# A change to a kernel

A Trainium2 kernel in raw Bass. Each change is traced through the code before it is run; then its result is given, and at the end why.

## The inputs

From the reference program:

~~~python
kernel_name = 'mk_macaron_d1_jaxref_r4_38c966'
~~~

The reference program's inputs, by name, type and shape:

~~~text
L0_attn_x: float32 [4, 512, 512]
L0_attn_w_in: float32 [2560, 512]
L0_attn_w_out: float32 [512, 512]
L0_ffn_switch_w: float32 [8, 262144]
L0_ffn_switch_b: float32 [8]
L0_ffn_w1: float32 [8, 32, 32]
L0_ffn_b1: float32 [8, 32]
L0_ffn_w2: float32 [8, 32, 32]
L0_ffn_b2: float32 [8, 32]
L0_ffn_w3: float32 [512, 512]
L0_ffn_b3: float32 [512]
~~~

## The kernel

This version passes the check below. Parts that the changes do not touch are left out, as marked.

~~~python
from contextlib import ExitStack
import concourse.bass as bass
from concourse import mybir
P = 128
ALU = mybir.AluOpType
ACT = mybir.ActivationFunctionType
AX = mybir.AxisListType
F32 = mybir.dt.float32
F32R = mybir.dt.float32r
BF16 = mybir.dt.bfloat16
B, S, D = 4, 512, 512
NT = S // P
KC = D // P
E, TOPK = 8, 2
HD = 32
HPC = P // HD
CHUNK = 64
ROLES = 5
GUARD = 1e-6
LN_EPS = 1e-5
RMS_EPS = 1.1920928955078125e-07
# ... lines 22 to 27 stand in the diff
class Steps:
    def __init__(self, eng, sem):
        self.eng, self.sem, self.base, self.n = eng, sem, 0, 0
    def mark(self, ins):
        self.n += 1
        ins.then_inc(self.sem, 1)
        return self.base + self.n
    def wait(self, value):
        self.eng.wait_ge(self.sem, value)
    def do(self, ins):
        self.wait(self.mark(ins))
def macaron_kernel(nc, x, w_in, w_out, switch_w, switch_b, w1, b1, w2, b2, w3, b3, out):
    x2_dram = nc.dram_tensor("x2_dram", (B, S, D), F32).ap()
    with ExitStack() as ctx:
        def sb(name, shape, dt=F32, into=ctx):
            return into.enter_context(nc.sbuf_tensor(name, shape, dt))
        def sem(name):
            return ctx.enter_context(nc.semaphore(name))
        with ExitStack() as region:
            route_w = sb("route_w", [P, NT, D // HD, E, HD], into=region)
        with ExitStack() as region:
            z_hi1 = sb("z_hi1", [P, KC, S], F32R, into=region)
            z_lo1 = sb("z_lo1", [P, KC, S], F32R, into=region)
            xa1 = sb("xa1", [P, NT, D], into=region)
            xt1 = sb("xt1", [P, KC, S], into=region)
            xt_hi1 = sb("xt_hi1", [P, KC, S], F32R, into=region)
            xt_lo1 = sb("xt_lo1", [P, KC, S], F32R, into=region)
            hf1 = sb("hf1", [P, TOPK, S], into=region)
            h_hi1 = sb("h_hi1", [P, TOPK, S], F32R, into=region)
            h_lo1 = sb("h_lo1", [P, TOPK, S], F32R, into=region)
# ... lines 58 to 68 left out
        with ExitStack() as region:
            xnr = sb("xnr", [P, NT * D], into=region)
        z_lo = sb("z_lo", [P, KC, S], F32R)
        with ExitStack() as region:
            xh = sb("xh", [P, KC, S], F32R, into=region)
# ... lines 74 to 80 stand in the diff
            kt = sb("kt", [P, S], into=region)
            vt = sb("vt", [P, S], into=region)
            rs_wide = sb("rs_wide", [P, NT, HPC, HD], into=region)
        xt = sb("xt", [P, KC, S])
        xt_hi = sb("xt_hi", [P, 2, S], F32R)
        xt_lo = sb("xt_lo", [P, 2, S], F32R)
        hf = sb("hf", [P, TOPK, S])
        h_hi = sb("h_hi", [P, TOPK, S], F32R)
        h_lo = sb("h_lo", [P, TOPK, S], F32R)
        z_hi = sb("z_hi", [P, KC, S], F32R)
        with ExitStack() as region:
            raw = sb("raw", [P, 3, ROLES * KC * P], into=region)
# ... lines 93 to 104 stand in the diff
        qt = sb("qt", [P, S])
        q_sq = sb("q_sq", [P, S])
        yt = sb("yt", [P, S])
        x1p = sb("x1p", [P, NT, D])
        ident = sb("ident", [P, P])
        ones = sb("ones", [P, P])
# ... lines 111 to 120 stand in the diff
        mv = sb("mv", [P, B, NT, 2])
        rstd = sb("rstd", [P, B, NT])
        mv1 = sb("mv1", [P, NT, 2])
        rstd1 = sb("rstd1", [P, NT])
        neg_half = sb("neg_half", [P, NT * HPC])
        ms = sb("ms", [P, NT * HPC])
        rs = sb("rs", [P, NT * HPC])
# ... lines 128 to 130 left out
        part = sb("part", [P, E])
        lmix = sb("lmix", [P, B, E])
        lg = sb("lg", [P, B, E])
        lg2 = sb("lg2", [P, B, E])
        probs = sb("probs", [P, B, E])
        eq = sb("eq", [P, B, E])
        rank = sb("rank", [P, E])
# ... lines 138 to 148 stand in the diff
        def is_late(f):
            return isinstance(f, int) and f >= B
        def ffn_set(f):
            return (late1 if f % 2 else late0) if is_late(f) else ffn0
        def xt_slot(f, c):
            return c if is_late(f) else c % 2
# ... lines 155 to 158 left out
        def hid_set(f, c):
            return hid1 if is_late(f) and c % 2 else hid0
        banks = [ctx.enter_context(nc.psum_tensor(f"bank{i}", [P, 512], F32)) for i in range(8)]
        in_bank = banks[0:4]
        t_bank = banks[4:6]
        o_bank = banks[6:8]
        s_small = sem("s_small")
        s_xr = [sem(f"s_xr{i}") for i in range(2)]
        SW_PARTS = [1, 1, 4, 4]
        s_sw = [[sem(f"s_sw{t}_{i}") for i in range(parts)] for t, parts in enumerate(SW_PARTS)]
# ... lines 169 to 174 left out
        s_pc = sem("s_pc")
# ... lines 176 to 178 left out
        s_wlo = sem("s_wlo")
        s_wlp = sem("s_wlp")
# ... lines 181 to 188 left out
        s_sel = [sem("s_sel1"), sem("s_sel2")]
# ... lines 190 to 194 left out
        s_h = sem("s_h")
        s_gelu = sem("s_gelu")
        s_hh = sem("s_hh")
        s_hl = sem("s_hl")
        s_ob = sem("s_ob")
        s_obf = sem("s_obf")
# ... lines 201 to 209 left out
        s_in = sem("s_in")
        s_ina = sem("s_ina")
        s_u = sem("s_u")
        s_sq = sem("s_sq")
# ... lines 214 to 220 left out
        s_gv = sem("s_gv")
        s_w = sem("s_w")
        s_y = sem("s_y")
        s_yh = sem("s_yh")
# ... lines 225 to 230 stand in the diff
        last_base = row_base + (B - 1) * len(ROW)
        late_base = last_base + NT
        def bank_of(job, name=None):
            return {"A2": t_bank[0], "last A2": t_bank[0], "last A3": t_bank[1]}.get(name, o_bank[job % 2])
# ... lines 235 to 240 left out
        def job_late(f, name):
            n, r = int(name[1]), f - B
            if name[0] == "O":
                return late_base + (n if r == 0 else KC + 8 * (r - 1) + 2 * n + 1)
            return late_base + KC + (8 * r + 2 * n if r < B - 1 else 8 * (B - 1) + n)
        EVENTS = [(0, t, 0, B) for t in range(NT)]
        EVENTS += [(1, 0, 0, B - 1), (1, 1, 0, B - 1), (1, 0, B - 1, B), (1, 1, B - 1, B),
                   (1, 2, 0, B - 1), (1, 2, B - 1, B), (1, 3, 0, B - 1), (1, 3, B - 1, B)]
        def event(phase, t, whole):
            return 1 + max(n for n, (p, u, lo, hi) in enumerate(EVENTS) if (p, u) == (phase, t)
                           and (whole or lo == 0))
        def mm3(pe, res, a_hi, a_lo, b_hi, b_lo, start, stop):
            pe.matmul(res, a_hi, b_hi, start=start, stop=False)
            pe.matmul(res, a_hi, b_lo, start=False, stop=False)
            return pe.matmul(res, a_lo, b_hi, start=False, stop=stop)
        block = ctx.enter_context(nc.Block())
        @block.sync
        def _(sp):
            def row_of(src, f):
                return src[f].rearrange("(t p) d -> p t d", p=P)
            def chunk_load(src, t, rows):
                dst = xa if t % 2 == 0 else x1p
                sp.dma_start(dst[:, 0:rows], src[0:rows, t * P:(t + 1) * P, :].rearrange("b p d -> p b d")
                             ).then_inc(s_xr[t % 2], 16)
            def weight_load(t):
                n = E * D // SW_PARTS[t]
                src = switch_w[:, t].rearrange("p d e c -> p (d e c)")
                dst = route_w[:, t].rearrange("p d e c -> p (d e c)")
# ... lines 269 to 277 stand in the diff
                chunk_load(x, t, B)
                weight_load(t)
            for t in range(2, NT):
                sp.wait_ge(s_rn, event(0, t - 2, True))
# ... lines 282 to 285 left out
            sp.wait_ge(s_rn, event(0, 2, True))
            sp.dma_start(xa[:], row_of(x, 0)).then_inc(s_xa, 16)
            sp.dma_start(raw[:, 0, 0:KC * D].rearrange("p (k n) -> p k n", k=KC), w3).then_inc(s_raw[0], 16)
            sp.dma_start(raw[:, 1, 0:KC * D].rearrange("p (k n) -> p k n", k=KC), w_out).then_inc(s_raw[1], 16)
            sp.wait_ge(s_rn, event(0, 3, True))
            sp.dma_start(raw[:, 2, :], w_in[0]).then_inc(s_raw[2], 16)
            for g, split, n in ((1, s_wlp, 1), (2, s_wlp, 2), (3, s_wlo, 1)):
                sp.wait_ge(split, n)
                sp.dma_start(raw[:, (g + 2) % 3, :], w_in[g]).then_inc(s_raw[2 + g], 16)
            def store_x2(b, t, src, job):
                sp.wait_ge(s_obf, job + 1)
                sp.dma_start(x2_dram[b, t * P:(t + 1) * P, :], src[:, t, :]).then_inc(s_x2, 16)
            with sp.Fori(0, B - 1) as b:
                sp.wait_ge(s_obf, b * len(ROW) + row_base)
                sp.dma_start(xa[:], row_of(x, b + 1)).then_inc(s_xa, 16)
                for t in range(NT):
                    store_x2(b, t, x1p, job_row(b, f"A{t}"))
            sp.wait_ge(s_x2, 16 * NT * (B - 1))
            sp.wait_ge(s_obf, last_base)
            chunk_load(x2_dram, 0, B - 1)
            chunk_load(x2_dram, 1, B - 1)
            sp.wait_ge(s_rn, event(1, 0, False))
            chunk_load(x2_dram, 2, B - 1)
            sp.wait_ge(s_rn, event(1, 1, False))
            chunk_load(x2_dram, 3, B - 1)
            sp.wait_ge(s_in, IN_JOBS * B)
            for t in range(NT - 1):
                weight_load(t)
            sp.wait_ge(s_y, KC * B)
# ... lines 315 to 317 left out
            sp.wait_ge(s_rn, event(1, 2, False))
            sp.dma_start(xa[:], row_of(x2_dram, 0)).then_inc(s_xa, 16)
            sp.wait_ge(s_rm, 2 * NT)
            sp.dma_start(xa1[:], row_of(x2_dram, 1)).then_inc(s_xa1, 16)
            sp.dma_start(x1p[:], row_of(x2_dram, 2)).then_inc(s_xa2, 16)
            for f in range(B, 2 * B):
                for t in range(NT):
                    sp.wait_ge(s_obf, job_late(f, f"W{t}") + 1)
                    sp.dma_start(out[f - B, t * P:(t + 1) * P, :], x1[:, t, :]).then_inc(s_out[t], 16)
                if f == B:
                    sp.wait_ge(s_x2, 16 * NT * B)
                    sp.dma_start(xa[:], row_of(x2_dram, B - 1)).then_inc(s_xa, 16)
            for t in range(NT):
                sp.wait_ge(s_out[t], 16 * B)
        @block.tensor
        def _(pe):
            def route(phase):
                if phase == 1:
                    pe.wait_ge(s_obf, last_base + 1)
                for t in range(NT):
                    pe.wait_ge(s_rn, event(phase, t, True))
                    xn = xnw if t % 2 == 0 else xnr
                    for d in range(D // HD):
                        if d % (D // HD // SW_PARTS[t]) == 0:
                            pe.wait_ge(s_sw[t][d // (D // HD // SW_PARTS[t])], 16 * (phase + 1))
                        mm = pe.matmul(o_bank[0][:, 0:E * HD], xn[:, d * P:(d + 1) * P],
                                       route_w[:, t, d],
                                       start=(t == 0 and d == 0), stop=(t == NT - 1 and d == D // HD - 1))
                    mm.then_inc(s_rm, 1)
            def logits(phase):
                if phase == 1:
                    pe.wait_ge(s_obf, last_base + 2)
                pe.wait_ge(s_mix, phase + 1)
                pe.matmul(o_bank[1][:, 0:B * E], ones[:], lmix[:].rearrange("p b e -> p (b e)"),
# ... lines 352 to 364 left out
                tp.then_inc(s_t1, 1)
            def hidden(f, c, after_row, after_ffn):
                use = ffn_set(f)
                if c == 0:
# ... lines 369 to 376 stand in the diff
                        pe.wait_ge(s_ina, IN_JOBS * after_row + 17 + j)
                        if j == 2:
# ... lines 379 to 386 stand in the diff
                use = ffn_set(f)
                if c == 0:
                    pe.wait_ge(s_sel[1], f + 1)
# ... lines 390 to 399 stand in the diff
                for k in chunks:
                    chunk_wait(k)
                    mm = mm3(pe, bank[:], a_hi[:, k, tok], a_lo[:, k, tok], w_hi[:, k, :], w_lo[:, k, :],
                             k == 0, k == KC - 1)
                if chunks[-1] == KC - 1:
                    mm.then_inc(s_ob, 1)
            def w3_tile(f, t, job, bank):
                use = ffn_set(f)
# ... lines 408 to 412 left out
                project(t, bank, use["z_hi"], use["z_lo"], w3_hi, w3_lo, chunk_wait=z_ready)
            def out_tile(b, t, bank, chunks=range(KC)):
# ... lines 415 to 417 left out
                project(t, bank, y_hi, y_lo, wo_hi, wo_lo, chunks)
            def t2(b, t):
                if t == 0:
                    pe.wait_ge(s_gelu, H_JOBS * (b + 1))
                pe.wait_ge(s_xn1, NT * b + t + 1)
                for c in range(KC):
                    tp = pe.transpose(in_bank[t][:, c * P:(c + 1) * P],
                                      xnw[:, t * D + c * P:t * D + (c + 1) * P], ident[:])
                tp.then_inc(s_t2, 1)
            def in_part(b, first):
                for c in range(KC):
                    if first:
                        pe.wait_ge(s_whi, 3 + c)
                        if c < 3:
                            pe.wait_ge(s_wlo, (1, 3, 2)[c])
                        else:
                            pe.wait_ge(s_wlp, 3)
                    for r in range(ROLES):
                        j = ROLES * c + r
                        bank = in_bank[j % 4]
# ... lines 438 to 441 left out
                        if j == 0:
                            pe.wait_ge(s_t2h, NT * (b + 1))
                            for k in range(KC):
                                pe.matmul(bank[:], win_hi[:, c, r, k, :], xh[:, k, :], start=(k == 0), stop=False)
# ... lines 446 to 453 left out
                        for k in range(KC):
                            mm = pe.matmul(bank[:], win_lo[:, c, r, k, :], xbf[:, k, :], start=False,
                                           stop=(k == KC - 1))
                        mm.then_inc(s_in, 1)
                        if r == JOB_A:
# ... lines 459 to 461 left out
                            for t in range(NT):
                                mm = pe.matmul(t_bank[0][:, t * HPC:(t + 1) * HPC], q_sq[:, t * P:(t + 1) * P],
                                               head_of[:], start=True, stop=True)
                            mm.then_inc(s_ms, 1)
                        if r == (JOB_V if c == KC - 1 else JOB_G):
# ... lines 467 to 469 left out
                            for t in range(NT):
                                mm = pe.transpose(t_bank[1][:, t * P:(t + 1) * P],
                                                  rs_wide[:, t].rearrange("p j c -> p (j c)"), ident[:])
                            mm.then_inc(s_rst, 1)
            def row_end(b):
                f = b + 1
                def do(name, chunks=range(KC)):
                    job, n = job_row(b, name), int(name[1])
                    bank = bank_of(row_base + ROW.index(name), name)
                    if name[0] == "O":
                        experts_out(f, n, job, bank)
                    elif name[0] == "W":
                        w3_tile(f, n, job, bank)
                    else:
                        if chunks[0] == 0 and bank in o_bank:
                            bank_free(job)
                        out_tile(b, n, bank, chunks)
# ... lines 487 to 511 left out
            pe.wait_ge(s_pc, 1)
# ... lines 513 to 525 left out
            pe.wait_ge(s_wlp, 1)
# ... lines 527 to 548 left out
            pe.wait_ge(s_obf, late_base)
# ... lines 550 to 575 left out
        def _(act):
            def load_table(func):
                act.activation(table_out[:], two[:], func)
            def route_exp(phase):
                act.wait_ge(s_sh, phase + 1)
                act.activation(probs[:], lg[:], ACT.Exp).then_inc(s_exp, 1)
            def t1_out(f, c):
                use = ffn_set(f)
                act.wait_ge(s_t1, KC * f + c + 1)
                if is_late(f) and f > B + 1:
                    if c == 0:
                        act.wait_ge(s_zl, KC * (f - 1))
                        act.wait_ge(s_h, H_JOBS * (f - 1))
                elif c == 0 and not (isinstance(f, int) and f in (0, B + 1)):
                    act.wait_ge(s_zl, KC * f)
# ... lines 591 to 603 stand in the diff
                    act.wait_ge(s_ob, read_job + 1)
                for k in range(TOPK):
                    act.wait_ge(s_gelu, H_JOBS * f + TOPK * c + k + 1)
                    act.activation(hi[:, k, :], src[:, k, :], ACT.Copy).then_inc(s_hh, 1)
            def z_out(f, c, job):
                act.wait_ge(s_obf, job + 1)
                if is_late(f) and f >= B + 2 and c == 0:
                    act.wait_ge(s_ob, job_late(f - 2, "W3") + 1)
                use = ffn_set(f)
                act.activation(use["z_hi"][:, c, :], use["xt"][:, c, :], ACT.Copy).then_inc(s_zh, 1)
# ... lines 614 to 627 left out
            def t2_out(b):
                for t in range(NT):
                    act.wait_ge(s_t2, NT * b + t + 1)
                    src = in_bank[t][:].rearrange("p (c s) -> p c s", c=KC)
                    cols = slice(t * P, (t + 1) * P)
# ... lines 633 to 637 left out
            def group(b, c):
                def bank(r):
                    act.wait_ge(s_in, IN_JOBS * b + ROLES * c + r + 1)
                    return in_bank[(ROLES * c + r) % 4][:]
                src = bank(JOB_Q)
# ... lines 643 to 649 left out
                act.activation(decay[:], src, ACT.Sigmoid, bias=two[:]).then_inc(s_ina, 1)
# ... lines 651 to 653 left out
                act.activation(ms[:], t_bank[0][:, 0:NT * HPC], ACT.Identity, scale=1.0 / HD,
                               bias=rms_eps[:]).then_inc(s_mse, 1)
# ... lines 656 to 667 left out
            def split_hi(i, dst, src):
                act.wait_ge(s_raw[i], 16)
                act.activation(dst, src, ACT.Copy).then_inc(s_whi, 1)
# ... lines 671 to 680 left out
            act.wait_ge(s_small, 16 * 6)
            act.activation(b3_half[:], b3_half[:], ACT.Copy, scale=0.5).then_inc(s_b3, 1)
            act.wait_ge(s_pc, 1)
# ... lines 684 to 688 left out
            act.wait_ge(s_wlo, 2)
            act.wait_ge(s_wlp, 3)
# ... lines 691 to 721 left out
        def _(pool):
            own = Steps(pool, s_po)
            for ap, value in ((ident, 0.0), (diag, 0.0), (head_of, 1.0), (neg_half, -0.5), (two, 2.0), (ones, 1.0),
                              (rms_eps, RMS_EPS)):
                own.mark(pool.memset(ap[:], value))
            for e in range(E):
                own.mark(pool.memset(rank[:, e:e + 1], float(E - e)))
            own.wait(own.n)
            own.mark(pool.affine_select(out=ident[:], in_=ident[:], compare_op=ALU.not_equal, fill=1.0, base=0,
                                        pattern=[[-1, P]], channel_multiplier=1))
            for j in range(HPC):
                own.do(pool.affine_select(out=diag[:], in_=diag[:], compare_op=ALU.not_equal, fill=1.0,
# ... lines 734 to 741 stand in the diff
                pool.tensor_tensor(rstd[:, lo:hi, t], mv[:, lo:hi, t, 1], neg_half[:, 0:hi - lo],
                                   ALU.pow).then_inc(s_rp, 1)
            def xt_split(f, c):
                pool.wait_ge(s_t1e, KC * f + c + 1)
                if c >= 2 and not is_late(f):
                    pool.wait_ge(s_h, H_JOBS * f + TOPK * (c - 1))
                use, slot = ffn_set(f), xt_slot(f, c)
                pool.tensor_tensor(use["xt_lo"][:, slot, :], use["xt"][:, c, :], use["xt_hi"][:, slot, :],
                                   ALU.subtract).then_inc(s_xtl, 1)
            def z_split(f, c):
                use = ffn_set(f)
                pool.wait_ge(s_zh, KC * f + c + 1)
                pool.tensor_tensor(use["z_lo"][:, c, :], use["xt"][:, c, :], use["z_hi"][:, c, :],
                                   ALU.subtract).then_inc(s_zl, 1)
            def residual_bias(f, t):
                ap = ffn_input(f)[0][:, t, :]
                pool.wait_ge(s_xn, NT * f + t + 1)
                pool.tensor_tensor(ap, ap, b3_half[:], ALU.add).then_inc(s_xb, 1)
# ... lines 760 to 764 left out
            def group(b, c):
# ... lines 766 to 772 left out
                pool.tensor_tensor(rs_wide[:].rearrange("p t j c -> p (t j) c"),
                                   rs[:].unsqueeze(2).to_broadcast([P, NT * HPC, HD]),
                                   ones[:, 0:1].unsqueeze(2).to_broadcast([P, NT * HPC, HD]),
                                   ALU.mult).then_inc(s_rsw, 1)
                pool.wait_ge(s_ina, IN_JOBS * b + ROLES * c + JOB_G + 1)
                pool.tensor_tensor(gv[:], gt[:], vt[:], ALU.mult).then_inc(s_gv, 1)
                pool.wait_ge(s_gv, KC * b + c + 1)
                pool.tensor_tensor(vt[:], vt[:], gv[:], ALU.subtract).then_inc(s_w, 1)
            def split_lo(i, dst, src, hi):
                pool.wait_ge(s_whi, i + 1)
                pool.tensor_tensor(dst, src, hi, ALU.subtract).then_inc(s_wlp, 1)
# ... lines 784 to 801 left out
            with pool.Fori(0, B - 1) as b:
# ... lines 803 to 809 left out
                residual_bias(b + 1, 2)
                xt_split(b + 1, 2)
                xt_split(b + 1, 3)
                residual_bias(b + 1, 3)
# ... lines 814 to 819 stand in the diff
                    route_rstd(NT + c - 1)
            for n in range(NT + 2, len(EVENTS)):
                route_rstd(n)
            for c in range(KC):
                xt_split(B, c)
            for f in range(B, 2 * B):
                for c in range(KC):
                    z_split(f, c)
                    residual_bias(f, c)
                    if f + 1 < 2 * B and c in (1, 2):
# ... lines 830 to 832 left out
        def _(ve):
            own = Steps(ve, s_ve)
            def route_event(n):
                phase, t, lo, hi = EVENTS[n]
                slot = xa if t % 2 == 0 else x1p
                xn = xnw if t % 2 == 0 else xnr
                if lo == 0:
                    ve.wait_ge(s_xr[t % 2], 16 * (2 * phase + t // 2 + 1))
                def src(b):
                    return x1[:, t, :] if lo > 0 else slot[:, b, :]
                for b in range(lo, hi):
                    m = own.mark(ve.bn_stats(stats[:, b, :], src(b)))
                own.wait(m)
                for b in range(lo, hi):
                    m = own.mark(ve.bn_aggr(mv[:, b, t, :], stats[:, b, :]))
                own.wait(m)
                ve.tensor_scalar(mv[:, lo:hi, t, 1], mv[:, lo:hi, t, 1], LN_EPS, None, ALU.add).then_inc(s_rv, 1)
                ve.wait_ge(s_rp, n + 1)
                if t >= 2:
                    ve.wait_ge(s_rm, NT * phase + t - 1)
                for b in range(lo, hi):
                    dst = xn[:].rearrange("p (d b c) -> p d b c", b=B, c=HD)[:, :, b, :]
                    ins = ve.tensor_scalar(dst, src(b).rearrange("p (d c) -> p d c", c=HD),
                                           mv[:, b, t, 0:1], rstd[:, b, t:t + 1], ALU.subtract, ALU.mult)
                ins.then_inc(s_rn, 1)
            def choose(phase):
                def over_e(ap):
                    return ap.unsqueeze(2).to_broadcast([P, B, E])
                ve.wait_ge(s_rm, NT * (phase + 1))
                acc = o_bank[0][:, 0:E * HD].rearrange("p (e c) -> p e c", e=E)
                scratch = prod[:].rearrange("p k f e -> p (k f e)")[:, 0:E * HD].rearrange("p (e c) -> p e c", e=E)
                own.do(ve.tensor_tensor(scratch, acc, diag[:].unsqueeze(1).to_broadcast([P, E, HD]), ALU.mult))
                own.do(ve.tensor_reduce(part[:], scratch, AX.X, ALU.add))
                ve.tensor_tensor(lmix[:], part[:].unsqueeze(1).to_broadcast([P, B, E]), over_e(head_of[:]),
                                 ALU.mult).then_inc(s_mix, 1)
                ve.wait_ge(s_lg, phase + 1)
                own.do(ve.tensor_tensor(lg[:], o_bank[1][:, 0:B * E].rearrange("p (b e) -> p b e", b=B),
                                        sw_bias[:].unsqueeze(1).to_broadcast([P, B, E]), ALU.add))
                rank_b = rank[:].unsqueeze(1).to_broadcast([P, B, E])
                for k, of in enumerate((lg, lg2)):
                    own.do(ve.tensor_reduce(red[:], of[:], AX.X, ALU.max))
                    ins = ve.tensor_tensor(of[:], of[:], over_e(red[:]), ALU.subtract)
                    if k == 0:
                        ins.then_inc(s_sh, 1)
                        ve.wait_ge(s_sh, phase + 1)
                    else:
                        own.do(ins)
                    own.do(ve.scalar_tensor_tensor(out=eq[:], in0=of[:], scalar=0.0, in1=rank_b,
                                                   op0=ALU.is_equal, op1=ALU.mult))
                    own.do(ve.tensor_reduce(red[:], eq[:], AX.X, ALU.max))
                    own.do(ve.tensor_tensor(pick[:, :, k, :], eq[:], over_e(red[:]), ALU.is_equal))
# ... lines 884 to 918 stand in the diff
                ve.wait_ge(*loaded)
                for t in range(NT):
                    ve.tensor_scalar(xnw[:, t * D:(t + 1) * D], src[:, t, :], mv[:, bass.ds(row, 1), t, 0],
                                     rstd[:, bass.ds(row, 1), t], ALU.subtract, ALU.mult).then_inc(s_xn, 1)
            def split_hidden(f, c, read_job):
                src, hi, lo = hid_set(f, c)
                for k in range(TOPK):
                    ve.wait_ge(s_gelu, H_JOBS * f + TOPK * c + k + 1)
                    if k == 0 and read_job is not None:
                        ve.wait_ge(s_ob, read_job + 1)
                    own.do(ve.tensor_copy(hi[:, k, :], src[:, k, :]))
                    ve.tensor_tensor(lo[:, k, :], src[:, k, :], hi[:, k, :], ALU.subtract).then_inc(s_hl, 1)
            def hidden_lo(f, c):
                src, hi, lo = hid_set(f, c)
# ... lines 933 to 942 stand in the diff
                ve.wait_ge(s_ob, job + 1)
                ve.tensor_tensor(x1[:, t, :], bank[:], ffn_input(f)[0][:, t, :],
                                 ALU.add).then_inc(s_obf, 1)
            def norm1(f, t):
                ve.wait_ge(s_p1, NT * f + t + 1)
                ve.tensor_scalar(xnw[:, t * D:(t + 1) * D], x1[:, t, :], mv1[:, t, 0:1], rstd1[:, t:t + 1],
                                 ALU.subtract, ALU.mult).then_inc(s_xn1, 1)
            def w3_norm(f, t, job, bank):
                w3_add(f, t, job, bank)
                ve.wait_ge(s_obf, job + 1)
                m = own.mark(ve.bn_stats(stats[:, t, :], x1[:, t, :]))
                own.wait(m)
# ... lines 955 to 958 left out
                own.do(ve.bn_aggr(mv1[:, t, :], stats[:, t, :]))
                ve.tensor_scalar(mv1[:, t, 1:2], mv1[:, t, 1:2], LN_EPS, None, ALU.add).then_inc(s_v1, 1)
# ... lines 961 to 965 left out
            def out_add(t, job, bank, src, dst):
                ve.wait_ge(s_ob, job + 1)
                ve.tensor_tensor(dst[:, t, :], src[:, t, :], bank[:], ALU.add).then_inc(s_obf, 1)
            def t2_lo(b, t):
                ve.wait_ge(s_t2a, NT * b + t + 1)
                cols = slice(t * P, (t + 1) * P)
                ve.tensor_tensor(xl[:, :, cols], in_bank[t][:].rearrange("p (c s) -> p c s", c=KC),
                                 xh[:, :, cols], ALU.subtract).then_inc(s_t2v, 1)
            def group(b, c):
                job = IN_JOBS * b + ROLES * c
                ve.wait_ge(s_ina, job + JOB_A + 1)
                own.do(ve.tensor_scalar(decay[:], decay[:], A_MIN, A_MAX, ALU.max, ALU.min))
                first = decay[:].rearrange("p (n s) -> p n s", s=CHUNK)[:, :, 0:1]
                own.do(ve.tensor_scalar(starts[:].rearrange("p (n s) -> p n s", s=CHUNK)[:, :, 0:1], first,
                                        1.0 / GUARD, None, ALU.mult))
                pref_done = own.mark(ve.tensor_tensor_scan(pref[:], decay[:], starts[:], 0.0, ALU.mult, ALU.max))
                ve.wait_ge(s_ina, job + JOB_V + 1)
                ve.tensor_tensor(kt[:], kt[:], in_bank[(ROLES * c + JOB_V) % 4][:], ALU.mult).then_inc(s_u, 1)
                ve.wait_ge(s_u, KC * b + c + 1)
                own.wait(pref_done)
                in_done = own.mark(ve.scalar_tensor_tensor(out=pref[:], in0=pref[:], scalar=1.0, in1=kt[:],
                                                           op0=ALU.min, op1=ALU.mult))
                ve.wait_ge(s_rst, KC * b + c + 1)
                ve.tensor_tensor(qt[:], qt[:], t_bank[1][:], ALU.mult).then_inc(s_qn, 1)
                own.wait(in_done)
                own.do(ve.tensor_tensor_scan(kt[:], decay[:], pref[:], 0.0, ALU.mult, ALU.add))
                ve.wait_ge(s_qn, KC * b + c + 1)
                ve.tensor_tensor(yt[:], qt[:], kt[:], ALU.mult).then_inc(s_qm, 1)
                ve.wait_ge(s_qm, KC * b + c + 1)
                ve.wait_ge(s_ina, job + JOB_G + 1)
                own.do(ve.tensor_tensor(yt[:], yt[:], gt[:], ALU.mult))
                ve.wait_ge(s_w, KC * b + c + 1)
                ve.tensor_tensor(yt[:], yt[:], vt[:], ALU.add).then_inc(s_y, 1)
            def y_low(b, c):
                ve.wait_ge(s_yh, KC * b + c + 1)
                ve.tensor_tensor(y_lo[:, c, :], yt[:], y_hi[:, c, :], ALU.subtract).then_inc(s_yl, 1)
            def split_in(g):
                ve.wait_ge(s_whi, 3 + g)
                ve.tensor_tensor(win_lo[:, g].rearrange("p r k n -> p (r k n)"), raw[:, (g + 2) % 3, :],
                                 win_hi[:, g].rearrange("p r k n -> p (r k n)"), ALU.subtract).then_inc(s_wlo, 1)
# ... lines 1006 to 1010 left out
            ve.wait_ge(s_pc, 1)
            for n in range(NT):
                route_event(n)
            ve.wait_ge(s_rm, NT - 1)
            normalise(0, 0)
# ... lines 1016 to 1021 stand in the diff
            for c in range(KC):
                job = job_first(f"O{c}")
                if c < KC - 1:
# ... lines 1025 to 1032 left out
            own.do(ve.memset(starts[:], 0.0))
            base = own.base + own.n
            with ve.Fori(0, B - 1) as b:
                own.base, own.n = base + b * VE_ROW_STEPS, 0
# ... lines 1037 to 1044 left out
                for name in ROW:
                    job, n = job_row(b, name), int(name[1])
                    bank = bank_of(row_base + ROW.index(name), name)
                    if name[0] == "O":
                        if n < KC - 1:
                            split_hidden(b + 1, n + 1, job)
                        add_experts(b + 1, n, job, bank)
                        if n == 1:
                            own.do(ve.tensor_copy(x1p[:, NT - 1, :], x1[:, NT - 1, :]))
                    elif name[0] == "W":
                        w3_norm(b + 1, n, job, bank)
                    elif n < NT - 1:
                        out_add(n, job, bank, x1, x1p)
                    else:
                        out_add(n, job, bank, x1p, x1p)
                assert own.n == VE_ROW_STEPS, own.n
            own.base, own.n = base + (B - 1) * VE_ROW_STEPS, 0
# ... lines 1062 to 1065 left out
            for t in range(NT):
                out_add(t, job_last(f"A{t}"), bank_of(job_last(f"A{t}"), f"last A{t}"), x1, x1)
                if t < 2:
                    ve.wait_ge(s_obf, job_last(f"A{t}") + 1)
                    route_event(NT + 2 + t)
            ve.wait_ge(s_obf, late_base)
            for n in range(NT + 4, len(EVENTS)):
                route_event(n)
            ve.wait_ge(s_rm, 2 * NT - 1)
# ... lines 1075 to 1080 stand in the diff
            hidden_lo(B, 1)
            normalise(B + 1, 1)
            for f in range(B, 2 * B):
                for c in range(KC):
# ... lines 1085 to 1101 left out
                            hidden_lo(f + 1, 1)
                    if c < 2:
                        hidden_lo(f, c + 2)
            for t in range(NT):
# ... lines 1106 to 1112 stand in the diff
    from concourse.bass_utils import run_bass_kernel_spmd
    a = {k.replace("L0_attn_", "").replace("L0_ffn_", ""): np.asarray(v) for k, v in inputs.items()}
    w_in = a["w_in"].reshape(5, KC, P, KC, P)[[0, 3, 1, 2, 4]].transpose(1, 4, 0, 3, 2)
    arrays = {
# ... lines 1117 to 1119 left out
        "switch_w": a["switch_w"].reshape(E, NT, P, D // HD, HD).transpose(2, 1, 3, 0, 4),
        "switch_b": a["switch_b"],
        "w1": a["w1"].transpose(2, 1, 0),
        "b1": a["b1"].T,
        "w2": a["w2"].transpose(2, 1, 0),
        "b2": a["b2"].T,
# ... lines 1126 to 1138 left out
~~~

## The check

Each version is built for the chip and then run in the instruction-level simulator with its race detector on. The run must end, and the outputs must be finite and agree with the reference within bounds. A version can fail by a data race, a semaphore race, a deadlock, NaN or inf, wrong values, a read of memory that it has not written, or a refusal by the build. The simulator fills memory that was never written with NaN and refuses most reads of bytes that still belong to an earlier tile.

## Change 1, to the kernel above

~~~diff
--- before.py
+++ after.py
@@ -22,6 +22,8 @@
 A_MIN, A_MAX = 0.6, 0.9995
 TAKEN = -3e38
 FB = HD + 1
+PAIR = 2
+HALF = PAIR * HD
 JOB_Q, JOB_A, JOB_K, JOB_V, JOB_G = range(ROLES)
 IN_JOBS = ROLES * KC
 H_JOBS = TOPK * KC
@@ -74,7 +76,8 @@
             xl = sb("xl", [P, KC, S], F32R, into=region)
             xbf = sb("xbf", [P, KC, S], BF16, into=region)
             prod = sb("prod", [P, TOPK, FB, E], into=region)
-            w_diag = sb("w_diag", [P, TOPK, HPC, HD], into=region)
+            w_diag = sb("w_diag", [P, TOPK, PAIR, HD], into=region)
+            sb("diag_pad", [P, P], into=region)
             gv = sb("gv", [P, S], into=region)
             sb("r1_pad", [P, 2048 - TOPK * FB * E - TOPK * P - S], into=region)
             pref = sb("pref", [P, S], into=region)
@@ -93,12 +96,11 @@
         with ExitStack() as region:
             xt_hi_late = sb("xt_hi_late", [P, KC, S], F32R, into=region)
             xt_lo_late = sb("xt_lo_late", [P, KC, S], F32R, into=region)
-            sel1 = [sb(n, [P, TOPK, FB], into=region) for n in ("w1_sel1", "w2_sel1")]
-            w_hi1 = [sb(n, [P, TOPK, P], F32R, into=region) for n in ("w1_hi1", "w2_hi1")]
-            w_lo1 = [sb(n, [P, TOPK, P], F32R, into=region) for n in ("w1_lo1", "w2_lo1")]
-            b2_col1 = sb("b2_col1", [P, 1], into=region)
             prod_late = sb("prod_late", [P, TOPK, FB, E], into=region)
-            w_diag_late = sb("w_diag_late", [P, TOPK, HPC, HD], into=region)
+            w_diag_late = sb("w_diag_late", [P, TOPK, PAIR, HD], into=region)
+            set1 = [sb("w1_sel1", [P, TOPK, HD], into=region), sb("w2_sel1", [P, FB], into=region),
+                    sb("w1_hi1", [P, P], F32R, into=region), sb("w1_lo1", [P, P], F32R, into=region),
+                    sb("w2_hi1", [P, 3, HALF], F32R, into=region), sb("w2_lo1", [P, 3, HALF], F32R, into=region)]
         y_hi = sb("y_hi", [P, KC, S], F32R)
         y_lo = sb("y_lo", [P, KC, S], F32R)
         decay = sb("decay", [P, S])
@@ -111,10 +113,11 @@
         head_of = sb("head_of", [P, HPC])
         diag = sb("diag", [P, HD])
         tab = [sb(n, [P, FB, E]) for n in ("w1_tab", "w2_tab")]
-        sel0 = [sb(n, [P, TOPK, FB]) for n in ("w1_sel", "w2_sel")]
-        w_hi0 = [sb(n, [P, TOPK, P], F32R) for n in ("w1_hi", "w2_hi")]
-        w_lo0 = [sb(n, [P, TOPK, P], F32R) for n in ("w1_lo", "w2_lo")]
-        b2_col0 = sb("b2_col", [P, 1])
+        pair_of = sb("pair_of", [P, PAIR])
+        b2_tab = sb("b2_tab", [P, E])
+        set0 = [sb("w1_sel0", [P, TOPK, HD]), sb("w2_sel0", [P, FB]),
+                sb("w1_hi0", [P, P], F32R), sb("w1_lo0", [P, P], F32R),
+                sb("w2_hi0", [P, 3, HALF], F32R), sb("w2_lo0", [P, 3, HALF], F32R)]
         b3_half = sb("b3_half", [P, D])
         sw_bias = sb("sw_bias", [P, E])
         stats = sb("stats", [P, NT, 6])
@@ -138,11 +141,16 @@
         red = sb("red", [P, B])
         fence = sb("fence", [P, 1])
         pick = sb("pick", [P, B, TOPK, E])
-        pick_g = sb("pick_g", [P, B, TOPK, E])
-        ffn0 = dict(z_hi=z_hi, z_lo=z_lo, sel=sel0, w_hi=w_hi0, w_lo=w_lo0, b2=b2_col0, xt=xt, xt_hi=xt_hi,
+        pick_p = sb("pick_p", [P, B, E])
+        pick_g = sb("pick_g", [P, B, E])
+        gate_p = sb("gate_p", [P, B])
+        b2_col = sb("b2_col", [P, B])
+        def weights(of):
+            return dict(sel=of[0:2], w1_hi=of[2], w1_lo=of[3], w2_hi=of[4], w2_lo=of[5])
+        ffn0 = dict(weights(set0), z_hi=z_hi, z_lo=z_lo, xt=xt, xt_hi=xt_hi,
                     xt_lo=xt_lo, prod=prod, w_diag=w_diag)
         late0 = dict(ffn0, xt_hi=xt_hi_late, xt_lo=xt_lo_late, prod=prod_late, w_diag=w_diag_late)
-        late1 = dict(z_hi=z_hi1, z_lo=z_lo1, sel=sel1, w_hi=w_hi1, w_lo=w_lo1, b2=b2_col1, xt=xt1, xt_hi=xt_hi1,
+        late1 = dict(weights(set1), z_hi=z_hi1, z_lo=z_lo1, xt=xt1, xt_hi=xt_hi1,
                      xt_lo=xt_lo1, prod=prod_late, w_diag=w_diag_late)
         hid0 = (hf, h_hi, h_lo)
         hid1 = (hf1, h_hi1, h_lo1)
@@ -225,6 +233,7 @@
         s_yl = sem("s_yl")
         s_ve = sem("s_ve")
         s_po = sem("s_po")
+        s_pad = sem("s_pad")
         FIRST = ["O0", "O1", "O2", "O3", "W0", "W1", "W2", "W3"]
         ROW = ["A0", "A1", "O0", "O1", "O2", "O3", "A2", "W0", "W1", "W2", "W3", "A3"]
         row_base = len(FIRST)
@@ -269,9 +278,10 @@
                 for i in range(SW_PARTS[t]):
                     sp.dma_start(dst[:, i * n:(i + 1) * n], src[:, i * n:(i + 1) * n]).then_inc(s_sw[t][i], 16)
             def table_loads():
-                for n, (w, bias) in enumerate(((w1, b1), (w2, b2))):
+                for n, w in enumerate((w1, w2)):
                     sp.dma_start(tab[n][:, 0:HD, :], w.partition_broadcast(HPC)).then_inc(s_small, 16)
-                    sp.dma_start(tab[n][:, HD, :], bias.partition_broadcast(HPC)).then_inc(s_small, 16)
+                sp.dma_start(tab[1][:, HD, :], b1.partition_broadcast(HPC)).then_inc(s_small, 16)
+                sp.dma_start(b2_tab[:], b2.partition_broadcast(HPC)).then_inc(s_small, 16)
                 sp.dma_start(b3_half[:], b3.partition_broadcast(P)).then_inc(s_small, 16)
                 sp.dma_start(sw_bias[:], switch_b.partition_broadcast(P)).then_inc(s_small, 16)
             for t in range(2):
@@ -369,8 +379,8 @@
                     pe.wait_ge(s_sel[0], f + 1)
                 pe.wait_ge(s_t1e, KC * f + c + 1)
                 pe.wait_ge(s_xtl, KC * f + c + 1)
-                for k in range(TOPK):
-                    j = TOPK * c + k
+                for k in range(PAIR):
+                    j = PAIR * c + k
                     if j >= 4:
                         pe.wait_ge(s_gelu, H_JOBS * f + j - 3)
                     elif after_row is not None:
@@ -379,8 +389,16 @@
                             pe.wait_ge(s_u, KC * (after_row + 1))
                     elif after_ffn:
                         pe.wait_ge(s_gelu, H_JOBS * f - 3 + j)
-                    mm3(pe, in_bank[j % 4][:], use["w_hi"][0][:, k, :], use["w_lo"][0][:, k, :],
-                        use["xt_hi"][:, xt_slot(f, c), :], use["xt_lo"][:, xt_slot(f, c), :], True, True).then_inc(s_h, 1)
+                half = [slice(k * HALF, (k + 1) * HALF) for k in range(PAIR)]
+                dst = [in_bank[(PAIR * c + k) % 4][:] for k in range(PAIR)]
+                slot = xt_slot(f, c)
+                for k in range(PAIR):
+                    pe.matmul(dst[k], use["w1_hi"][half[k], :], use["xt_hi"][half[k], slot, :], start=True, stop=False)
+                for k in range(PAIR):
+                    pe.matmul(dst[k], use["w1_lo"][half[k], :], use["xt_hi"][half[k], slot, :], start=False, stop=False)
+                for k in range(PAIR):
+                    pe.matmul(dst[k], use["w1_hi"][half[k], :], use["xt_lo"][half[k], slot, :], start=False,
+                              stop=True).then_inc(s_h, 1)
             def bank_free(job):
                 pe.wait_ge(s_obf, job - 1)
             def experts_out(f, c, job, bank, first=False):
@@ -390,10 +408,12 @@
                 if not first:
                     bank_free(job)
                 _, hi, lo = hid_set(f, c)
-                for k in range(TOPK):
-                    pe.wait_ge(s_hl, H_JOBS * f + TOPK * c + k + 1)
-                    mm = mm3(pe, bank[:], use["w_hi"][1][:, k, :], use["w_lo"][1][:, k, :], hi[:, k, :],
-                             lo[:, k, :], k == 0, k == TOPK - 1)
+                for k in range(PAIR):
+                    pe.wait_ge(s_hl, H_JOBS * f + PAIR * c + k + 1)
+                    out_cols = slice(HALF, 3 * HALF) if k == 0 else slice(0, 2 * HALF)
+                    mm = mm3(pe, bank[:], use["w2_hi"][:].rearrange("p j c -> p (j c)")[:, out_cols],
+                             use["w2_lo"][:].rearrange("p j c -> p (j c)")[:, out_cols], hi[:, k, :],
+                             lo[:, k, :], k == 0, k == PAIR - 1)
                 mm.then_inc(s_ob, 1)
             def project(t, bank, a_hi, a_lo, w_hi, w_lo, chunks=range(KC), chunk_wait=lambda k: None):
                 tok = slice(t * P, (t + 1) * P)
@@ -591,13 +611,15 @@
                 act.activation(use["xt"][:, c, :], t_bank[c % 2][:], ACT.Copy)
                 act.activation(use["xt_hi"][:, xt_slot(f, c), :], t_bank[c % 2][:], ACT.Copy).then_inc(s_t1e, 1)
             def gelu(f, c):
+                if c == 0:
+                    act.wait_ge(s_sel[1], f + 1)
                 for k in range(TOPK):
                     act.wait_ge(s_h, H_JOBS * f + TOPK * c + k + 1)
                     if is_late(f) or not (isinstance(f, int) and f == 0 and c == 0):
                         bufs = 2 if is_late(f) else 1
                         act.wait_ge(s_hl, H_JOBS * f + TOPK * (c - bufs) + k + 1)
                     act.activation(hid_set(f, c)[0][:, k, :], in_bank[(TOPK * c + k) % 4][:], ACT.Gelu,
-                                   bias=ffn_set(f)["sel"][0][:, k, HD:FB]).then_inc(s_gelu, 1)
+                                   bias=ffn_set(f)["sel"][1][:, HD:FB]).then_inc(s_gelu, 1)
             def hidden_hi(f, c, read_job):
                 src, hi, _ = hid_set(f, c)
                 if read_job is not None:
@@ -734,8 +756,12 @@
                                           base=-HD * j, pattern=[[-1, HD]], channel_multiplier=1))
             own.do(pool.affine_select(out=head_of[:], in_=head_of[:], compare_op=ALU.is_ge, fill=0.0, base=0,
                                       pattern=[[-HD, HPC]], channel_multiplier=1))
-            pool.affine_select(out=head_of[:], in_=head_of[:], compare_op=ALU.is_ge, fill=0.0, base=HD - 1,
-                               pattern=[[HD, HPC]], channel_multiplier=-1).then_inc(s_pc, 1)
+            own.do(pool.affine_select(out=head_of[:], in_=head_of[:], compare_op=ALU.is_ge, fill=0.0, base=HD - 1,
+                                      pattern=[[HD, HPC]], channel_multiplier=-1))
+            own.mark(pool.memset(set0[4][:].bitcast(F32), 0.0))
+            own.mark(pool.memset(set0[5][:].bitcast(F32), 0.0))
+            own.wait(own.n)
+            pool.tensor_tensor(pair_of[:], head_of[:, 0:PAIR], head_of[:, PAIR:HPC], ALU.add).then_inc(s_pc, 1)
             def route_rstd(n):
                 _, t, lo, hi = EVENTS[n]
                 pool.wait_ge(s_rv, n + 1)
@@ -814,6 +840,10 @@
                 for c in range(KC):
                     z_split(b + 1, c)
                 ln_rstd(b + 1)
+            pool.wait_ge(s_wlo, 3)
+            pool.wait_ge(s_wlp, 3)
+            pool.memset(set1[4][:].bitcast(F32), 0.0).then_inc(s_pad, 1)
+            pool.memset(set1[5][:].bitcast(F32), 0.0).then_inc(s_pad, 1)
             for c in range(KC):
                 group(B - 1, c)
                 if c in (1, 2):
@@ -884,35 +914,58 @@
                     if k == 0:
                         own.do(ve.scalar_tensor_tensor(out=lg2[:], in0=pick[:, :, 0, :], scalar=TAKEN, in1=lg[:],
                                                        op0=ALU.mult, op1=ALU.add))
+            def by_half(phase):
+                own.do(ve.tensor_copy(pick_p[0:HALF], pick[0:HALF, :, 0, :]))
+                own.do(ve.tensor_copy(pick_p[HALF:P], pick[HALF:P, :, 1, :]))
             def gate(phase):
                 ve.wait_ge(s_exp, phase + 1)
                 own.do(ve.tensor_reduce(red[:], probs[:], AX.X, ALU.add))
                 own.do(ve.reciprocal(red[:], red[:]))
                 own.do(ve.tensor_tensor(probs[:], probs[:], red[:].unsqueeze(2).to_broadcast([P, B, E]), ALU.mult))
-                for k in range(TOPK):
-                    m = own.mark(ve.tensor_tensor(pick_g[:, :, k, :], pick[:, :, k, :], probs[:], ALU.mult))
+                m = own.mark(ve.tensor_tensor(pick_g[:], pick_p[:], probs[:], ALU.mult))
+                n = own.mark(ve.tensor_tensor(eq[:], pick[:, :, 0, :], pick[:, :, 1, :], ALU.add))
+                own.wait(m)
+                m = own.mark(ve.tensor_reduce(gate_p[:], pick_g[:], AX.X, ALU.add))
+                own.wait(n)
+                own.do(ve.tensor_tensor(eq[:], eq[:], probs[:], ALU.mult))
+                own.do(ve.tensor_tensor(eq[:], eq[:], b2_tab[:].unsqueeze(1).to_broadcast([P, B, E]), ALU.mult))
+                own.do(ve.tensor_reduce(b2_col[:], eq[:], AX.X, ALU.add))
                 own.wait(m)
             def select(row, f, n):
                 use = ffn_set(f)
-                prod, w_diag, choice = use["prod"], use["w_diag"], (pick, pick_g)[n]
-                sel, hi, lo = use["sel"][n], use["w_hi"][n], use["w_lo"][n]
-                for k in range(TOPK):
-                    m = own.mark(ve.tensor_tensor(
-                        prod[:, k], tab[n][:],
-                        choice[:, bass.ds(row, 1), k, :].to_broadcast([P, FB, E]), ALU.mult))
-                own.wait(m)
-                own.do(ve.tensor_reduce(sel[:], prod[:], AX.X, ALU.add))
-                for k in range(TOPK):
-                    m = own.mark(ve.tensor_tensor(
-                        w_diag[:, k], sel[:, k, 0:HD].unsqueeze(1).to_broadcast([P, HPC, HD]),
-                        head_of[:].unsqueeze(2).to_broadcast([P, HPC, HD]), ALU.mult))
-                if n == 1:
-                    m = own.mark(ve.tensor_tensor(use["b2"][:], sel[:, 0, HD:FB], sel[:, 1, HD:FB], ALU.add))
-                own.wait(m)
-                own.do(ve.tensor_copy(hi[:].rearrange("p k (j c) -> p k j c", j=HPC), w_diag[:]))
-                ve.tensor_tensor(lo[:].rearrange("p k (j c) -> p k j c", j=HPC), w_diag[:],
-                                 hi[:].rearrange("p k (j c) -> p k j c", j=HPC),
-                                 ALU.subtract).then_inc(s_sel[n], 1)
+                w_diag = use["w_diag"]
+                if n == 0:
+                    prod, out = use["prod"][:, :, 0:HD, :], use["sel"][0]
+                    for k in range(TOPK):
+                        m = own.mark(ve.tensor_tensor(
+                            prod[:, k], tab[0][:, 0:HD, :],
+                            pick[:, bass.ds(row, 1), k, :].to_broadcast([P, HD, E]), ALU.mult))
+                    own.wait(m)
+                    for k in range(TOPK):
+                        m = own.mark(ve.tensor_reduce(out[:, k, :], prod[:, k], AX.X, ALU.add))
+                    own.wait(m)
+                    for k in range(TOPK):
+                        m = own.mark(ve.tensor_tensor(
+                            w_diag[:, k], out[:, k, :].unsqueeze(1).to_broadcast([P, PAIR, HD]),
+                            pair_of[:].unsqueeze(2).to_broadcast([P, PAIR, HD]), ALU.mult))
+                    own.wait(m)
+                    full = w_diag[:].rearrange("p k j c -> p (k j c)")
+                    hi, lo = use["w1_hi"][:], use["w1_lo"][:]
+                else:
+                    prod, out = use["prod"][:, 0], use["sel"][1]
+                    own.do(ve.tensor_tensor(prod, tab[1][:], pick_p[:, bass.ds(row, 1), :].to_broadcast([P, FB, E]),
+                                            ALU.mult))
+                    own.do(ve.tensor_reduce(out[:], prod, AX.X, ALU.add))
+                    own.do(ve.scalar_tensor_tensor(
+                        out=w_diag[:, 0], in0=out[:, 0:HD].unsqueeze(1).to_broadcast([P, PAIR, HD]),
+                        scalar=gate_p[:, bass.ds(row, 1)], in1=pair_of[:].unsqueeze(2).to_broadcast([P, PAIR, HD]),
+                        op0=ALU.mult, op1=ALU.mult))
+                    if is_late(f):
+                        ve.wait_ge(s_pad, 2)
+                    full = w_diag[:, 0].rearrange("p j c -> p (j c)")
+                    hi, lo = use["w2_hi"][:, 1, :], use["w2_lo"][:, 1, :]
+                own.do(ve.tensor_copy(hi, full))
+                ve.tensor_tensor(lo, full, hi, ALU.subtract).then_inc(s_sel[n], 1)
                 ve.wait_ge(s_sel[n], f + 1)
             def normalise(f, row):
                 src, *loaded = ffn_input(f)
@@ -933,10 +986,12 @@
                 for k in range(TOPK):
                     ve.wait_ge(s_hh, H_JOBS * (f - B) + TOPK * c + k + 1)
                     ve.tensor_tensor(lo[:, k, :], src[:, k, :], hi[:, k, :], ALU.subtract).then_inc(s_hl, 1)
+            def b2_of(f):
+                return b2_col[:, f - B:f - B + 1] if is_late(f) else b2_col[:, bass.ds(f, 1)]
             def add_experts(f, c, job, bank):
                 ve.wait_ge(s_ob, job + 1)
                 use = ffn_set(f)
-                ve.scalar_tensor_tensor(out=use["xt"][:, c, :], in0=bank[:], scalar=use["b2"][:],
+                ve.scalar_tensor_tensor(out=use["xt"][:, c, :], in0=bank[:], scalar=b2_of(f),
                                         in1=use["xt"][:, c, :], op0=ALU.add, op1=ALU.add).then_inc(s_obf, 1)
             def w3_add(f, t, job, bank):
                 ve.wait_ge(s_xb, NT * f + t + 1)
@@ -1016,6 +1071,7 @@
             ve.wait_ge(s_small, 16 * 6)
             choose(0)
             select(0, 0, 0)
+            by_half(0)
             gate(0)
             select(0, 0, 1)
             split_hidden(0, 0, None)
@@ -1075,6 +1131,7 @@
             normalise(B, 0)
             choose(1)
             select(0, B, 0)
+            by_half(1)
             gate(1)
             select(0, B, 1)
             hidden_lo(B, 0)
@@ -1106,7 +1163,7 @@
                 job = job_late(2 * B - 1, f"W{t}")
                 ve.wait_ge(s_out[t], 16 * (B - 1))
                 w3_add(2 * B - 1, t, job, bank_of(job))
-VE_ROW_STEPS = 54
+VE_ROW_STEPS = 52
 def kernel(**inputs):
     import numpy as np
     import concourse.bacc as bacc
~~~

### Trace

1. The diff, in order.
 - New constants PAIR = 2 and HALF = 64.
 - `w_diag` shrinks, with a pad to keep its region's size.
 - The late region is reordered: `prod_late`, `w_diag_late`, then `set1` of six tensors.
 - `set0`, `pair_of` and `b2_tab` are added; `sel0`, `w_hi0`, `w_lo0` and `b2_col0` go.
 - `pick_p`, `pick_g` [P,B,E], `gate_p`, `b2_col` and the dicts change; semaphore `s_pad` is new.
 - `table_loads` sends b1 to `tab[1]` and b2 to `b2_tab`.
 - `hidden` uses 64-row halves, and `experts_out` uses padded column windows.
 - `gelu` waits for `s_sel[1]` and reads its bias from `sel[1]`.
 - Pool zeroes `set0[4]`, `set0[5]`, builds `pair_of`, and after its row loop zeroes `set1[4]`, `set1[5]`.
 - `by_half`, `gate`, `select` and `b2_of` change; `VE_ROW_STEPS` goes from 54 to 52.

2. Loads. `s_small` gets 2 + 1 + 1 + 1 + 1 = 6 increments of 16, which matches `16 * 6`. `tab[0][:, HD, :]` is no longer written; `select` reads only `tab[0][:, 0:HD, :]`, so no unwritten byte is read.

3. Algebra of w1. `w_diag[:, k, j, c]` flattens to column k*64 + j*32 + c, and `pair_of[p, j]` is `head_of[p, j] + head_of[p, j+2]`. Rows 0..63 therefore give hidden rows of expert 0 in output partitions 0..63 and of expert 1 in 64..127, for heads 0 and 1. The halves start at partitions 0 and 64, two row tiles, and they write two different banks `(2c+k) % 4`. The Trainium skill's PSUM page makes same-bank writes from different row tiles the hazard; here the banks differ. Each bank gets one start, one middle and one stop.

4. Algebra of w2. The weight sits in block 1 of `[P, 3, 64]`. For k = 0 columns 64..191 are [w, pad], for k = 1 columns 0..127 are [pad, w]. Both matmul groups cover all 128 output partitions, so the result is correct only while blocks 0 and 2 hold zeros. `gate_p` follows `pick_p`, and `b2_col` sums pick times probability times b2, which reproduces the old sum.

5. Step count. Old `select`: 2+1+2+1 = 6 and 2+1+2+1+1 = 7, in all 13. New: 2+2+2+1 = 7 and 1+1+1+1 = 4, in all 11. The difference of 2 agrees with 54 to 52. In `gate`, `own.wait(m)` with a later mark outstanding counts increments of one FIFO engine, so each value has one meaning.

6. Does ACT read its bias too early? `gelu` waits `s_sel[1] >= f + 1`, and the final increment of `select(.., 1)` follows the reduce that writes `sel[1]`. For f = 0, `select(0, 0, 1)` does not depend on gelu. That closes both the read and the cycle.

7. `set0` pads. Pool's `own.wait(own.n)` after both memsets stands before the `s_pc` increment, and VE waits `s_pc` at its start. In VE, `select` writes only block 1 of those tensors. The pads of `set0` stay zero, provided no other tensor shares their bytes; `set0` is allocated directly in `ctx` after the regions closed.

8. `set1` pads: which bytes are they? `raw` opens at some base and takes 3*2560*4 = 30720 bytes; its region closes. The late region opens at the same base. Offsets: `xt_hi_late` 0..8192, `xt_lo_late` ..16384, `prod_late` 2*33*8*4 = 2112 to 18496, `w_diag_late` 512 to 19008, `w1_sel1` 256 to 19264, `w2_sel1` 132 to 19396, `w1_hi1` to 19908, `w1_lo1` to 20420, `w2_hi1` 768 to 21188, `w2_lo1` to 21956. Alignment padding could shift these by some tens of bytes only.

9. What else has those bytes? The late region also closes before `y_hi = sb("y_hi", ...)`, so the following tensors reuse the same base: `y_hi` 0..8192, `y_lo` ..16384, `decay` ..18432, `qt` ..20480, `q_sq` 20480..22528, `yt` ..24576, `x1p` ..32768. This agrees with the code: `raw[:, 2, :]`, bytes 20480..30720, is loaded only after `event(0, 3, True)`, which frees `x1p`. Hence `w2_hi1` lies across the end of `qt` and in `q_sq`, and `w2_lo1` lies wholly in `q_sq`.

10. Are the raw readers done at the memset? Pool waits `s_wlo >= 3` and `s_wlp >= 3`. These cover VE's and Pool's splits, which follow ACT's `s_whi`. The overlap with `raw` closes.

11. Are users of `q_sq` done? The memsets stand before `for c in range(KC): group(B - 1, c)`. The last row's group is still to come. In it `q_sq` is filled from the JOB_Q bank, then PE reads `q_sq[:, t * P:(t + 1) * P]` as lhsT and increments `s_ms`; VE writes `qt` by `qt * t_bank[1]`. The line that fills `q_sq` is left out, but PE's read is printed, and the buffer must be filled anew for each c.

12. Can anything order the memsets before PE's read of `q_sq` for c = 0 of row 3? Their only signal is `s_pad`, and its only printed waiter is `select` for a late f, after the last row. Later Pool increments in program order start with `group(B - 1, 0)`: `rs_wide`, scaled from `rs`, comes after the mean square, which needs that very PE read. So no later Pool signal can precede the read. Waits before the memset (`ln_rstd(3)`) order only what went before it. Pool's memset of bytes in `q_sq` and the last row's fill and read are unordered: a write against a write and a read on other engines.

13. If the memset happened to run early, the second consequence remains: the four groups of row 3 overwrite the zeros with squares of q, and nothing zeroes `set1` again. On a chip, for f = 5 and f = 7, `late1`, the pad windows of step 4 would then add finite garbage to half the output partitions.

14. Weighing. Loads, algebra, step count and `set0` close. The `set1` memset overlaps `qt` and `q_sq` with no ordering on any schedule, and the overwritten zeros of step 13 come only behind that. The forecast is that the race detector reports the memset against the last row's use of `q_sq` or `qt`, before any output comparison.

Verdict before the run: it fails with a data race (chance of passing: 5 in 100).

### Result

The version failed with a data race.

~~~text
RaceCondition: Single-core race (core 0)
WRITE(q_sq) without proper synchronization with prior op WRITE(w2_hi1) which is Pool instruction #150, but this WRITE is only synchronized with Pool instructions through #149.
Prior Instruction I-3631 :  PL Memset wait:S[s_wlp]>=3 out=[dt.float32@w2_hi1_set:[[192, 128], [1, 192]]] mode=Const constant=0  update:S[s_pad]++1
Current Instruction I-3080 : ACT Activation wait:S[s_in]>=61 out=[dt.float32@q_sq_set:[[512, 128], [1, 512]]] in=[dt.float32@bank0_set:[[512, 128], [1, 512]], 0, 1, 0] func=ActivationFunctionType.Square  update:S[s_sq]++1
~~~

## Trying a fix

Steps 9, 11 and 12 found it. Pool instruction #150 is the `w2_hi1` memset; ACT's `q_sq` write waits `s_in` >= 61, row 3's first job, and knows Pool only through #149. The memsets must follow the last row's `q_sq` and `qt` uses, which also keeps the zeros.

~~~diff
--- before.py
+++ after.py
@@ -841,12 +841,14 @@
                     z_split(b + 1, c)
                 ln_rstd(b + 1)
-            pool.wait_ge(s_wlo, 3)
-            pool.wait_ge(s_wlp, 3)
-            pool.memset(set1[4][:].bitcast(F32), 0.0).then_inc(s_pad, 1)
-            pool.memset(set1[5][:].bitcast(F32), 0.0).then_inc(s_pad, 1)
             for c in range(KC):
                 group(B - 1, c)
                 if c in (1, 2):
                     route_rstd(NT + c - 1)
+            pool.wait_ge(s_wlo, 3)
+            pool.wait_ge(s_wlp, 3)
+            pool.wait_ge(s_ms, KC * B)
+            pool.wait_ge(s_y, KC * B)
+            pool.memset(set1[4][:].bitcast(F32), 0.0).then_inc(s_pad, 1)
+            pool.memset(set1[5][:].bitcast(F32), 0.0).then_inc(s_pad, 1)
             for n in range(NT + 2, len(EVENTS)):
                 route_rstd(n)
~~~

`s_ms` at 16 puts PE's last `q_sq` read before the memsets, and `s_y` at 16 does so for VE's last use of `qt`. VE's last group needs nothing from Pool after `group(B - 1, 3)`, so no cycle appears. The late `select` still waits for `s_pad`. What remains is a hidden second fault in the late phase, which the failed run never reached, such as an ordering in left-out lines. Chance of passing: 82 in 100.

The patched version passed the check.

The pass confirms that the memsets belong after the last group; the patched version was not run on a chip. It does not test each wait alone. The patch cures the fault. Its `s_ms` wait is redundant beside `s_y`: VE waits for `s_rst`, which PE raises after its `q_sq` matmuls. Given up is the memsets' overlap with the last row's groups. No other printed place needs mending.

## Why change 1 failed

The code gives the rule: tensors of closed regions share bytes with later tensors, so a write under one name needs an order with each read or write of the same bytes under the other. Before the change VE alone filled this weight set, in late `select`, after its own last groups.

A chip would be harmed (not run): the engines are independent processors by the Trainium skill's overview, and the groups after the first write `q_sq` after the memsets, so zeros of `set1` are lost.

The trace in hindsight. The forecast was right, by the real cause. Steps 8, 9 and 12 decided it, and their byte offsets recount correctly.

Step 13 is false in one place: garbage added "to half the output partitions". For k = 0 the pad feeds outputs 64..127, for k = 1 outputs 0..63, so all 128 are touched. Its "squares of q" also omits that, without alignment padding, the first 60 bytes of `w2_hi1` lie at the end of `qt`. Its condition that the memset ran early is not needed either: PE transposes the first group's `rs_wide`, which Pool writes after the memsets, before PE goes on to the later groups; PE's wait for that write is in left-out lines.

Step 11 left the filler of `q_sq` open; the message gives ACT's Square. Step 12's claim about later Pool signals rested partly on left-out lines of Pool's `group`.

The patched version lacks step 13's second fault, since it zeroes after the last group.

To carry over. When a change adds an early fill to a tensor in a closed region, lay out the region's byte offsets against the tensors allocated later at the same base. Check that the fill is ordered with every use of its bytes under each tensor it overlaps, and that no write to those bytes falls between the fill and the last read of the filled values.
